# A change to a kernel

A Trainium2 kernel in raw Bass. Each change is traced through the code before it is run; then its result is given, and at the end why.

## The inputs

The reference program's inputs, by name, type and shape:

~~~text
x: float32 [8, 112, 256]
ctx_512: float32 [8, 375, 128]
L0_attn_Wih_q: float32 [1024, 256]
L0_attn_Whh_q: float32 [1024, 256]
L0_attn_b_q: float32 [1024]
L0_attn_Wih_k: float32 [1024, 256]
L0_attn_Whh_k: float32 [1024, 256]
L0_attn_b_k: float32 [1024]
L0_attn_Wq1: float32 [64, 256]
L0_attn_bq1: float32 [64]
L0_attn_Wq2: float32 [1024, 64]
L0_attn_bq2: float32 [1024]
L0_attn_Wk1: float32 [64, 256]
L0_attn_bk1: float32 [64]
L0_attn_Wk2: float32 [256, 64]
L0_attn_bk2: float32 [256]
L0_attn_Wv: float32 [256, 256]
L0_attn_bv: float32 [256]
L0_attn_Wo: float32 [256, 1024]
L0_xattn_Wq: float32 [256, 256]
L0_xattn_bq: float32 [256]
L0_xattn_Wk: float32 [128, 256]
L0_xattn_bk: float32 [256]
L0_xattn_Wv: float32 [128, 256]
L0_xattn_bv: float32 [256]
L0_ffn_w_gate: int32 [768, 256]
L0_ffn_w_up: int32 [768, 256]
L0_ffn_w_down: int32 [256, 768]
L1_attn_Wq: float32 [256, 256]
L1_attn_bq: float32 [256]
L1_attn_Wk: float32 [256, 256]
L1_attn_bk: float32 [256]
L1_attn_Wv: float32 [256, 256]
L1_attn_bv: float32 [256]
L1_attn_Wo: float32 [256, 256]
L1_attn_bo: float32 [256]
L1_xattn_Wq: float32 [256, 256]
L1_xattn_bq: float32 [256]
L1_xattn_Wk: float32 [128, 256]
L1_xattn_bk: float32 [256]
L1_xattn_Wv: float32 [128, 256]
L1_xattn_bv: float32 [256]
L1_xattn_Wo: float32 [256, 256]
L1_xattn_bo: float32 [256]
L1_ffn_gate_w: float32 [9, 256]
L1_ffn_dyn_gate_w: float32 [8, 128, 256]
L1_ffn_dyn_up_w: float32 [8, 128, 256]
L1_ffn_dyn_down_w: float32 [8, 256, 128]
L1_ffn_sh_gate_w: float32 [1, 512, 256]
L1_ffn_sh_up_w: float32 [1, 512, 256]
L1_ffn_sh_down_w: float32 [1, 256, 512]
L2_attn_Wq: float32 [256, 1024]
L2_attn_Wk: float32 [256, 512]
L2_attn_Wv: float32 [256, 512]
L2_attn_Wo: float32 [1024, 256]
L2_xattn_ln1_g: float32 [256]
L2_xattn_ln1_b: float32 [256]
L2_xattn_ln2_g: float32 [256]
L2_xattn_ln2_b: float32 [256]
L2_xattn_a1_wq: float32 [16, 256, 32]
L2_xattn_a1_wk: float32 [16, 256, 32]
L2_xattn_a1_wv: float32 [16, 256, 32]
L2_xattn_a1_li1_w: float32 [512, 256]
L2_xattn_a1_li1_b: float32 [256]
L2_xattn_a1_lnx_g: float32 [256]
L2_xattn_a1_lnx_b: float32 [256]
L2_xattn_a1_lny_g: float32 [256]
L2_xattn_a1_lny_b: float32 [256]
L2_xattn_a1_ln3_g: float32 [256]
L2_xattn_a1_ln3_b: float32 [256]
L2_xattn_a1_li2_w: float32 [256, 1024]
L2_xattn_a1_li2_b: float32 [1024]
L2_xattn_a1_li3_w: float32 [1024, 256]
L2_xattn_a1_li3_b: float32 [256]
L2_xattn_a2_wq: float32 [16, 256, 32]
L2_xattn_a2_wk: float32 [16, 128, 32]
L2_xattn_a2_wv: float32 [16, 128, 32]
L2_xattn_a2_li1_w: float32 [512, 256]
L2_xattn_a2_li1_b: float32 [256]
L2_xattn_a2_lnx_g: float32 [256]
L2_xattn_a2_lnx_b: float32 [256]
L2_xattn_a2_lny_g: float32 [128]
L2_xattn_a2_lny_b: float32 [128]
L2_xattn_a2_ln3_g: float32 [256]
L2_xattn_a2_ln3_b: float32 [256]
L2_xattn_a2_li2_w: float32 [256, 1024]
L2_xattn_a2_li2_b: float32 [1024]
L2_xattn_a2_li3_w: float32 [1024, 256]
L2_xattn_a2_li3_b: float32 [256]
L2_ffn_w1_w: float32 [1024, 256]
L2_ffn_w1_s: float32 [1024]
L2_ffn_w2_w: float32 [1024, 256]
L2_ffn_w2_s: float32 [1024]
L2_ffn_h1_w: float32 [1024, 1024]
L2_ffn_h1_s: float32 [1024]
L2_ffn_h2_w: float32 [1024, 1024]
L2_ffn_h2_s: float32 [1024]
L2_ffn_w3_w: float32 [256, 1024]
L2_ffn_w3_s: float32 [256]
L3_attn_Wp: float32 [256, 40]
L3_attn_bp: float32 [40]
L3_attn_Wv: float32 [256, 256]
L3_attn_Wo: float32 [256, 256]
L3_xattn_Wq: float32 [256, 256]
L3_xattn_Wkv: float32 [512, 128]
L3_xattn_Wo: float32 [256, 256]
L3_ffn_gate_w: float32 [1024, 256]
L3_ffn_up_w: float32 [1024, 256]
L3_ffn_down_w: float32 [256, 1024]
L3_ffn_s_in: float32 [1]
L3_ffn_s_in_down: float32 [1]
~~~

## The kernel

This version passes the check below. Parts that the changes do not touch are left out, as marked.

~~~python
import numpy as np
import concourse.bass as bass
import concourse.mybir as mybir
from concourse.alu_op_type import AluOpType as ALU
F32 = mybir.dt.float32
BF16 = mybir.dt.bfloat16
I32 = mybir.dt.int32
ACT = mybir.ActivationFunctionType
AX = mybir.AxisListType.X
P = 128
B, S, D = 8, 112, 256
T = B * S
KD = D // P
CK, CD = 375, 128
CC = 3
CR = CK // CC
HALF = B // 2
# ... lines 18 to 22 left out
    def __init__(self, nc, stack, name, step=1):
        self.sem = stack.enter_context(nc.semaphore(name))
        self.step, self.sent, self.base = step, 0, 0
    def up(self):
        self.sent += self.step
        return self.sem, self.step
    def __call__(self, n):
        return self.sem, self.base + n * self.step
    def now(self):
        return self.sem, self.sent
    def count(self):
        return (self.sent - self.base) // self.step
class Signals:
    def __init__(self, nc, stack):
        self.every = []
        def new(name):
            self.every.append(Signal(nc, stack, name))
            return self.every[-1]
        self.stage_done = new("stage_done")
        self.vstep = new("vstep")
        self.gstep = new("gstep")
        self.astep = new("astep")
        self.stat_ready = new("stat_ready")
        self.rstd_ready = new("rstd_ready")
        self.xn_ready = new("xn_ready")
        self.xT_full = new("xT_full")
        self.xT_ready = new("xT_ready")
        self.q_full = new("q_full")
        self.q_ready = new("q_ready")
# ... lines 52 to 54 left out
        self.v_full = new("v_full")
        self.v_ready = new("v_ready")
        self.sc_full = new("sc_full")
        self.masked = new("masked")
        self.nmax_ready = new("nmax_ready")
        self.exp_done = new("exp_done")
        self.pt_full = new("pt_full")
        self.pt_v = new("pt_v")
        self.pt_a = new("pt_a")
        self.val_full = new("val_full")
# ... lines 65 to 67 left out
        self.oT_ready = new("oT_ready")
        self.y_full = new("y_full")
        self.y_read = new("y_read")
# ... lines 71 to 100 left out
        self.ctx_stat = new("ctx_stat")
        self.ctx_rstd = new("ctx_rstd")
        self.cn_ready = new("cn_ready")
        self.cT_full = new("cT_full")
# ... lines 105 to 114 stand in the diff
        self.quant_ready = new("quant_ready")
        self.h_hi = new("h_hi")
        self.h_mid = new("h_mid")
        self.xw_in = new("xw_in")
        self.whh_scaled = new("whh_scaled")
        self.share_ready = new("share_ready")
        self.sums_ready = new("sums_ready")
# ... lines 122 to 129 left out
class Region:
    def __init__(self, mem, start, words):
        self.mem, self.start, self.at, self.end = mem, start, start, start + words
# ... lines 133 to 149 left out
    def take(*dims, dt=F32, parts=P):
        n = int(np.prod(dims))
        n = n if dt is not BF16 else (n + 1) // 2
        for r in regions:
            if r.at + n <= r.end:
                return r.take(*dims, dt=dt, parts=parts)
        raise AssertionError(("no room for", dims))
    return take
class Core:
    def __init__(self, nc, stack, ins, layouts, out):
        self.nc, self.stack, self.ins, self.layouts, self.out = nc, stack, ins, layouts, out
        self.s = Signals(nc, stack)
        self.landed = {}
        words = 53100
        mem = stack.enter_context(nc.sbuf_tensor("memory", [P, words], F32))
        ps = stack.enter_context(nc.psum_tensor("banks", [P, 8, 512], F32))
        self.mem, self.banks = mem, ps
        self.bank = lambda n, parts=P, cols=512: ps[0:parts, n, 0:cols]
# ... lines 168 to 174 left out
        self.A = Region(mem, whole.at, 22528)
# ... lines 176 to 179 left out
        self.packs = {}
        self.stats = self.small.take(16, parts=S)
        self.minus_half = self.small.take(1)
# ... lines 183 to 186 left out
        self.at = {}
        self.ring, self.ring_at = (), 0
    def load(self, pack, region):
        landed = Signal(self.nc, self.stack, f"{pack}_landed", 16)
        self.landed[pack] = landed
        first, arrays = region.at, {}
# ... lines 193 to 198 left out
    def fill(self, n, read):
        if n in self.bank_free:
            self.nc.tensor.wait_ge(*self.bank_free[n])
        self.bank_free[n] = read
    def next_bank(self, key, read):
        n = self.ring[self.ring_at % len(self.ring)]
        self.ring_at += 1
        self.fill(n, read)
        self.at[key] = n
        return n
    def project(self, out, weights, acts):
        n = len(weights)
        for i in range(n):
            ins = self.nc.tensor.matmul(out, weights[i], acts[i], start=i == 0, stop=i == n - 1)
        return ins
    def tp(self, out, in_):
        n = in_.shape[0]
        return self.nc.tensor.transpose(out, in_, self.ident[0:n, 0:n])
# ... lines 217 to 230 left out
class Slots:
    def __init__(self, pieces, gaps):
        self.pieces, self.gaps, self.i = pieces, gaps, 0
    def next(self):
        n, i, gaps = len(self.pieces), self.i, self.gaps
        self.i += 1
        assert self.i <= gaps, (self.i, gaps)
        return self.pieces[-(-n * i // gaps):-(-n * (i + 1) // gaps)]
def start(k):
    nc, s = k.nc, k.s
    SP, PE, A, V, G = nc.sync, nc.tensor, nc.scalar, nc.vector, nc.gpsimd
# ... lines 242 to 244 left out
    k.ident, k.causal, k.upper, k.spread = c["ident"], c["causal"], c["upper"], c["spread"]
    k.rows16, k.rows32, k.rows64 = c["rows16"], c["rows32"], c["rows64"]
    k.prefix, k.ones, k.turn8 = c["prefix"], c["ones"], c["turn8"]
# ... lines 248 to 252 left out
def norm_half_dve(k, half, src, xn, xT, before):
    nc, s, V, st = k.nc, k.s, k.nc.vector, k.stats4
# ... lines 255 to 268 left out
    for j in range(HALF // 2):
        V.wait_ge(*s.xT_full(2 * before + j + 1))
        V.tensor_copy(xT[:, :, 2 * j:2 * j + 2, :], k.bank(j, P, 2 * KD * S).rearrange(
            "p (j k s) -> p k j s", j=2, k=KD)).then_inc(*s.xT_ready.up())
def norm_half_pool(k, before):
    s, G, st = k.s, k.nc.gpsimd, k.stats4
    G.wait_ge(*s.stat_ready(before + 1))
    G.tensor_tensor(st[:, :, 9], st[:, :, 8], k.minus_half[0:S, :].broadcast_to([S, HALF]),
                    ALU.pow).then_inc(*s.rstd_ready.up())
def norm_half_pe(k, xn, before):
    s, PE = k.s, k.nc.tensor
    for j in range(HALF):
        if j % 2 == 0:
            k.fill(j // 2, s.xT_ready(2 * before + j // 2 + 1))
        PE.wait_ge(*s.xn_ready(HALF * before + j + 1))
        for t in range(KD):
            at = ((j % 2) * KD + t) * S
            ins = k.tp(k.bank(j // 2, P, 2 * KD * S)[:, at:at + S], xn[:, j, t * P:(t + 1) * P])
        if j % 2:
            ins.then_inc(*s.xT_full.up())
# ... lines 289 to 295 stand in the diff
    prologue, epilogue = (), ()
    out_tiles = KD
    key_step, v_bias, bo = 1, True, False
    def __init__(self, k):
        self.k, self.nc, self.s = k, k.nc, k.s
        self.wide = self.nk > S
        self.Q = min(4, self.H)
# ... lines 303 to 309 stand in the diff
        self.turns = -(-self.out_tiles // 4)
        self.ring = (3,) if self.wide and self.H > 1 else (1, 2, 3) if self.wide else (2, 3)
    def take_common(self, take, bufs):
        k = self.k
        self.P_both = [take(self.Q, self.nk, parts=S) for _ in range(2)]
        self.PT_both = [take(self.C, self.Q * S) for _ in range(2)]
        rows = Region(k.mem, k.small.at, 96)
        self.bufs = bufs
        for u in bufs:
            u["nmax"], u["total"], u["inv"] = (rows.take(16, parts=S) for _ in range(3))
    def order(self):
# ... lines 321 to 323 left out
        for b in range(B):
            pieces = [(kind, b - 1, i) for kind, i in self.epilogue if b > 0]
            pieces += [(kind, b + 1, i) for kind, i in self.prologue if b + 1 < B]
            slots = Slots(pieces, self.gaps)
            for g in range(self.G):
# ... lines 329 to 334 left out
                if g:
                    yield "values", b, g - 1
                yield from slots.next()
            if b + 1 < B:
                yield from self.scoring(b + 1, 0, None)
            yield "values", b, self.G - 1
            yield "divide", b, 0
# ... lines 342 to 357 stand in the diff
        return self.k.x[:, b, :]
    def wait_prologue(self, b):
        s, PE = self.s, self.nc.tensor
        PE.wait_ge(*s.qm_ready(b + 1))
        PE.wait_ge(*s.k_ready(self.k_pieces * (b + 1)))
    def pe_begin(self):
        pass
    def act_begin(self):
        pass
    def dve_begin(self):
        pass
    def pool_begin(self):
        pass
# ... lines 371 to 380 left out
    def pe(self):
        k, s, PE = self.k, self.s, self.nc.tensor
        H, Q, G, C, nk, hd = self.H, self.Q, self.G, self.C, self.nk, self.hd
        k.ring, k.ring_at = self.ring, 0
        self.pe_begin()
        for step, b, i in self.order():
# ... lines 387 to 402 left out
            elif step == "turn":
                (g, c), gi = i, b * G + i[0]
                at, rows = self.chunks[c]
                P_sb = self.P_both[gi % 2]
# ... lines 407 to 483 left out
    def pe_more(self, step, b, i, u):
        pass
    def wait_keys(self, b):
        self.nc.tensor.wait_ge(*self.s.xT_ready(b + 1))
    def key_source(self):
        return [self.xT[:, j, :] for j in range(KD)]
    def act(self):
        k, s, A = self.k, self.s, self.nc.scalar
        H, Q, G, C, nk = self.H, self.Q, self.G, self.C, self.nk
        self.act_begin()
        for step, b, i in self.order():
            u = self.bufs[b % 2]
            if step == "scores" and self.wide:
                n, gi = i, b * G + i // Q
                A.wait_ge(*s.nmax_ready(b * H + n + 1))
                if gi >= 2:
                    A.wait_ge(*s.pt_full(C * (gi - 1)))
                A.activation(self.P_both[gi % 2][:, n % Q, :], k.bank((b * H + n) % 3, S, nk), ACT.Exp,
                             bias=u["nmax"][:, n:n + 1], scale=1.0,
                             accum_out=u["total"][:, n:n + 1]).then_inc(*s.exp_done.up())
            elif step == "weigh":
# ... lines 505 to 511 stand in the diff
                    A.wait_ge(*s.pt_full(gi - 1))
                for h in range(Q):
                    A.activation(P_sb[:, h, :], src[:, h, :], ACT.Exp, bias=u["nmax"][:, n + h:n + h + 1], scale=1.0,
                                 accum_out=u["total"][:, n + h:n + h + 1]).then_inc(*s.exp_done.up())
            elif step == "turn" and i[1] == 1:
                (g, c), gi = i, b * G + i[0]
                rows = self.chunks[c][1]
                A.wait_ge(*s.pt_full(C * gi + c + 1))
                if gi >= 2:
                    A.wait_ge(*s.val_full(gi - 1))
                A.copy(self.PT_both[gi % 2][0:rows, c, :], k.bank(4 + c, rows, Q * S)).then_inc(*s.pt_a.up())
            elif step == "k":
                kT, n, t0 = u["kT"], self.key_step, i * self.key_step
                A.wait_ge(*s.k_full(self.k_pieces * b + i + 1))
                bk = k.bank(k.at["k", b, i], P, n * nk)
                if self.k_bias is None:
                    A.copy(kT[:, t0:t0 + n, :], bk.rearrange("p (t n) -> p t n", t=n)).then_inc(*s.k_ready.up())
                else:
                    for t in range(n):
                        ins = A.activation(kT[:, t0 + t, :], bk[:, t * nk:(t + 1) * nk], ACT.Identity,
                                           bias=self.k_bias[:, t0 + t:t0 + t + 1], scale=1.0)
# ... lines 533 to 535 left out
    def act_more(self, step, b, i, u):
        pass
    def dve(self):
        k, s, nc, V = self.k, self.s, self.nc, self.nc.vector
        H, Q, G, C, nk, hd = self.H, self.Q, self.G, self.C, self.nk, self.hd
        self.dve_begin()
        for step, b, i in self.order():
            u = self.bufs[b % 2]
            if step == "scores" and self.wide:
                n = i
                V.wait_ge(*s.sc_full(b * H + n + 1))
                V.tensor_reduce(u["nmax"][:, n:n + 1], k.bank((b * H + n) % 3, S, nk), AX, ALU.max,
                                negate=True).then_inc(*s.nmax_ready.up())
            elif step == "weigh":
                gi, n = b * G + i, Q * i
                P_sb = self.P_both[gi % 2]
                src = k.bank(gi % 2, S, Q * nk).rearrange("p (h k) -> p h k", h=Q)
                if self.mask is not None:
                    V.wait_ge(*s.sc_full(gi + 1))
                    if gi >= 2:
# ... lines 556 to 568 stand in the diff
                    V.wait_ge(*s.sc_full(gi + 1))
                V.tensor_reduce(u["nmax"][:, n:n + Q], src, AX, ALU.max, negate=True).then_inc(*s.nmax_ready.up())
            elif step == "turn" and i[1] != 1:
                (g, c), gi = i, b * G + i[0]
                rows, PT_sb = self.chunks[c][1], self.PT_both[gi % 2]
                pt = k.bank(4 + c if self.wide else 4 + g % 2, rows, Q * S)
                V.wait_ge(*s.pt_full(C * gi + c + 1))
                if gi >= 2:
                    V.wait_ge(*s.val_full(gi - 1))
# ... lines 578 to 584 left out
            elif step == "values" and self.spread:
                g, gi, o = i, b * G + i, self.o
                V.wait_ge(*s.val_full(gi + 1))
# ... lines 588 to 629 left out
                V.tensor_copy(self.oT[:, t0:t0 + n, :], k.bank(k.at["oT", b, i], P, n * S).rearrange(
                    "p (t s) -> p t s", t=n)).then_inc(*s.oT_ready.up())
# ... lines 632 to 653 left out
    def dve_more(self, step, b, i, u):
        pass
    def dve_query(self, b, u, ps):
        s, V = self.s, self.nc.vector
# ... lines 658 to 667 left out
        s, V = self.s, self.nc.vector
# ... lines 669 to 673 left out
        s, V, x = self.s, self.nc.vector, self.k.x[:, b, :]
# ... lines 675 to 680 left out
    def dve_stats(self, src):
        s, V, st = self.s, self.nc.vector, self.k.stats
        V.bn_stats(st[:, 0:6], src).then_inc(*s.vstep.up())
        V.wait_ge(*s.vstep.now())
        V.memset(st[:, 10:11], 0.0)
        V.bn_aggr(st[:, 6:8], st[:, 0:6]).then_inc(*s.vstep.up())
        V.wait_ge(*s.vstep.now())
        V.tensor_scalar(st[:, 8:9], st[:, 7:8], EPS, None, ALU.add).then_inc(*s.stat_ready.up())
    def dve_norm(self, src, dst):
        s, V, st = self.s, self.nc.vector, self.k.stats
        V.wait_ge(*s.rstd_ready(s.stat_ready.count()))
        return V.tensor_scalar(dst, src, st[:, 6:7], st[:, 9:10], ALU.subtract, ALU.mult)
# ... lines 693 to 695 left out
        k, s, G = self.k, self.s, self.nc.gpsimd
        self.pool_begin()
        norms = 0
        for step, b, i in self.order():
# ... lines 700 to 715 left out
    def pool_more(self, step, b, i, u):
        pass
class Tiled(Attention):
    H, nk = 16, CK
    spread = False
    second = ()
    def __init__(self, k):
        super().__init__(k)
        self.ring = (4, 5, 7)
        self.turns = 1
        self.tiles = self.H * self.hd // P
        self.par = self.hd == 16
# ... lines 728 to 731 left out
        self.R, self.inv = take(self.tiles, S), take(self.H * self.hd, parts=S)
# ... lines 733 to 741 left out
        for at, (b, g) in enumerate(groups):
# ... lines 743 to 766 left out
        rows = slice(32 * r, 32 * r + 32)
# ... lines 768 to 771 left out
        k, s, PE = self.k, self.s, self.nc.tensor
# ... lines 773 to 827 left out
        gi, n = 4 * b + i, self.head(i, r)
# ... lines 829 to 832 left out
        k, s, A = self.k, self.s, self.nc.scalar
# ... lines 834 to 860 left out
        k, s, V = self.k, self.s, self.nc.vector
# ... lines 862 to 893 left out
        s, G = self.s, self.nc.gpsimd
# ... lines 895 to 906 left out
        k, s, V = self.k, self.s, self.nc.vector
# ... lines 908 to 919 left out
        s, V = self.s, self.nc.vector
# ... lines 921 to 931 left out
        s, V = self.s, self.nc.vector
# ... lines 933 to 942 left out
        s, V = self.s, self.nc.vector
# ... lines 944 to 953 left out
    nk = S
    keep = None
    def __init__(self, k):
        super().__init__(k)
        self.ring = (6, 7)
# ... lines 959 to 961 left out
        rows = Region(k.mem, k.small.at, 96)
        self.bufs = bufs
        for u in bufs:
            u["nmax"], u["total"], u["inv"] = (rows.take(16, parts=S) for _ in range(3))
        self.R, self.inv = take(self.tiles, S), take(self.H * self.hd, parts=S)
# ... lines 967 to 995 left out
        k, s, PE = self.k, self.s, self.nc.tensor
# ... lines 997 to 1034 left out
        k, s, A = self.k, self.s, self.nc.scalar
# ... lines 1036 to 1055 left out
        k, s, V = self.k, self.s, self.nc.vector
# ... lines 1057 to 1081 left out
    def pool_more(self, step, b, i, u):
        s, G = self.s, self.nc.gpsimd
        if step == "weights" and self.keep is not None:
            G.wait_ge(*s.exp_done(16 * b + 4 * i + 4))
            G.tensor_tensor(self.P_all[:, i], self.P_all[:, i], self.keep[0:S, :].unsqueeze(1).broadcast_to([S, 4, S]),
                            ALU.mult).then_inc(*s.masked.up())
        else:
            super().pool_more(step, b, i, u)
DEPTH = 5
# ... lines 1091 to 1099 left out
        self.bias = k.load("l0a_bias", k.biases)
# ... lines 1101 to 1103 left out
        self.xn = wk.take(HALF, D, parts=S)
# ... lines 1105 to 1111 left out
        flat = k.banks.rearrange("p n c -> p (n c)")
        self.slots = [flat[:, 1024 * l + 320:1024 * l + 576].rearrange("p (s c) -> p s c", s=4) for l in range(2)]
# ... lines 1114 to 1120 left out
        k, s, PE, GT, w, whh = self.k, self.s, self.nc.tensor, self.GT, self.w, self.whh
# ... lines 1122 to 1152 left out
        k, s, A = self.k, self.s, self.nc.scalar
# ... lines 1154 to 1178 left out
        k, s, G = self.k, self.s, self.nc.gpsimd
# ... lines 1180 to 1194 left out
        k, s, V, GT = self.k, self.s, self.nc.vector, self.GT
# ... lines 1196 to 1222 left out
        s, V = self.s, self.nc.vector
# ... lines 1224 to 1228 left out
        s, V, gates, prod = self.s, self.nc.vector, self.gates[:, l], self.prod[:, l]
        V.wait_ge(*s.act_tanh(2 * t + l + 1))
        V.scalar_tensor_tensor(out=prod, in0=gates[:, 1:3, :], scalar=1.0, in1=gates[:, 0:5:4, :], op0=ALU.add,
                               op1=ALU.mult).then_inc(*s.vstep.up())
        V.wait_ge(*s.vstep.now())
        V.scalar_tensor_tensor(out=gates[:, 0], in0=prod[:, 0], scalar=0.5, in1=prod[:, 1], op0=ALU.mult,
                               op1=ALU.add).then_inc(*s.cell_ready.up())
    def dve_state(self, t, l):
        s, V = self.s, self.nc.vector
# ... lines 1238 to 1240 left out
        V.scalar_tensor_tensor(out=self.h[:, l, 0], in0=self.gates[:, l, 3], scalar=1.0, in1=self.tc[:, l], op0=ALU.add,
                               op1=ALU.mult).then_inc(*s.h_hi.up())
    def dve_middle(self, t, l):
        s, V, h, upper = self.s, self.nc.vector, self.h[:, l], self.upper[l]
# ... lines 1245 to 1247 left out
        s, V, h, upper = self.s, self.nc.vector, self.h[:, l], self.upper[l]
# ... lines 1249 to 1251 left out
    H, nk, hd = 16, S, 64
# ... lines 1253 to 1255 left out
    prologue = (("hid", 0), ("hid", 1), ("queries", 0), ("queries", 1), ("keys", 0), ("v", 0))
    epilogue = (("oT", 0), ("oT", 1), ("y", 0))
    bo = None
    def __init__(self, k, lstm):
        self.mask = k.causal
        super().__init__(k)
        self.w, self.bias, self.hs = lstm.w, lstm.bias, lstm.hs
        take = buffers(Region(k.mem, k.Bm.start, 5000), Region(k.mem, k.after_pack, k.A.start + 22528 - k.after_pack))
# ... lines 1264 to 1278 left out
    def key_source(self):
        return [self.k.xnT[:, j, self.batch, :] for j in range(KD)]
# ... lines 1281 to 1350 left out
    def pe_begin(self):
        self.nc.tensor.wait_ge(*self.k.landed["l0x"].now())
    def act_begin(self):
        self.nc.scalar.wait_ge(*self.k.landed["l0x"].now())
    def dve_begin(self):
        self.nc.vector.wait_ge(*self.k.landed["l0x"].now())
    def wait_keys(self, b):
        self.nc.tensor.wait_ge(*self.k.ctx(b + 1))
    def key_source(self):
        return [self.ctx]
# ... lines 1361 to 1368 left out
    def dve_more(self, step, b, i, u):
        s, V, x = self.s, self.nc.vector, self.k.x[:, b, :]
        if step == "add":
            V.wait_ge(*s.o_ready(b + 1))
            V.tensor_tensor(x, x, self.o, ALU.add).then_inc(*s.x_ready.up())
# ... lines 1374 to 1402 left out
    def pe_begin(self):
        self.nc.tensor.wait_ge(*self.k.landed[self.pack].now())
    def act_begin(self):
        self.nc.scalar.wait_ge(*self.k.landed[self.pack].now())
    def dve_begin(self):
        k, s, V = self.k, self.s, self.nc.vector
        V.wait_ge(*k.landed[self.pack].now())
        self.dve_parity()
# ... lines 1411 to 1413 left out
    def key_source(self):
        return [self.ctx[:, self.batch % 2, :]]
# ... lines 1416 to 1434 left out
    def pe_begin(self):
        self.nc.tensor.wait_ge(*self.k.landed["l1a"].now())
    def act_begin(self):
        self.nc.scalar.wait_ge(*self.k.landed["l1a"].now())
    def dve_begin(self):
        self.nc.vector.wait_ge(*self.k.landed["l1a"].now())
        self.dve_parity()
# ... lines 1442 to 1489 left out
    def pe_begin(self):
        self.nc.tensor.wait_ge(*self.k.landed["l2a"].now())
    def dve_begin(self):
        self.nc.vector.wait_ge(*self.k.landed["rope"].now())
# ... lines 1494 to 1528 left out
    def pool_more(self, step, b, i, u):
        s, G = self.s, self.nc.gpsimd
        if step == "rot":
            dst, slot = self.turned(u, i)
            G.wait_ge(*s.q_ready(3 * b + i + 1))
            G.tensor_tensor(dst, dst, self.tmp[:, slot], ALU.add).then_inc(*s.rot_ready.up())
# ... lines 1535 to 1542 left out
    def row(self, n):
        return self.rows[0:S, n, :]
    def pe_begin(self):
        self.nc.tensor.wait_ge(*self.k.landed["l2x"].now())
    def act_begin(self):
        self.nc.scalar.wait_ge(*self.k.landed["l2x"].now())
    def dve_begin(self):
        self.nc.vector.wait_ge(*self.k.landed["l2x"].now())
        self.nc.vector.wait_ge(*self.k.landed["l2x_rows"].now())
# ... lines 1552 to 1565 left out
    def dve_stats(self, src):
        if src is not self.xo:
            self.nc.vector.wait_ge(*self.s.xm_ready(self.s.xl_ready.count()))
        super().dve_stats(src)
# ... lines 1570 to 1650 left out
    def key_source(self):
        return [self.yT[:, j, :] for j in range(KD)]
# ... lines 1653 to 1655 left out
class L2Block2(L2Block, Tiled):
# ... lines 1657 to 1665 left out
    epilogue = (("y", 0), ("stats3", 0), ("xn3", 0), ("xT3", 0))
    def __init__(self, k):
# ... lines 1668 to 1690 left out
    def key_source(self):
        return [self.cT]
    def pe_more(self, step, b, i, u):
# ... lines 1694 to 1702 left out
    def dve_more(self, step, b, i, u):
# ... lines 1704 to 1722 left out
    def pool_more(self, step, b, i, u):
        s, G, cst = self.s, self.nc.gpsimd, self.cst
        if step == "cstat":
            G.wait_ge(*s.ctx_stat(b + 1))
            G.tensor_tensor(cst[0:CR, :, 9], cst[0:CR, :, 8], self.k.minus_half[0:CR, :].broadcast_to([CR, CC]),
                            ALU.pow).then_inc(*s.ctx_rstd.up())
        elif step == "cn":
# ... lines 1730 to 1732 left out
            for c in range(CC):
                ins = G.tensor_scalar(self.cn[0:CR, c, :], self.ctx[0:CR, c, :], cst[0:CR, c, 6:7], cst[0:CR, c, 9:10],
                                      ALU.subtract, ALU.mult)
            ins.then_inc(*s.cn_ready.up())
# ... lines 1737 to 1835 stand in the diff
        self.k, self.nc, self.s = k, k.nc, k.s
    def gated_pe(self, i, xT, wg, wu):
        k, s, PE, n = self.k, self.s, self.nc.tensor, self.tiles
        flat = [xT[:, j].rearrange("p b s -> p (b s)") for j in range(KD)]
        PE.wait_ge(*s.xT_ready(2 * i + 2))
        for t in range(n):
            bk, at = self.HALF_BANKS[t % 3], n * i + t
# ... lines 1843 to 1846 left out
    def gated_act(self, i, scale=None):
        k, s, A, n = self.k, self.s, self.nc.scalar, self.tiles
        for t in range(n):
            bk, at = self.HALF_BANKS[t % 3], n * i + t
# ... lines 1851 to 1853 left out
            if scale is None:
                A.activation(self.g_sb[:, t % 2, :], k.bank(bk, P, HT), ACT.Silu).then_inc(*s.silu_ready.up())
            else:
                A.activation(self.g_sb[:, t % 2, :], k.bank(bk, P, HT), ACT.Silu,
                             scale=scale[:, t:t + 1]).then_inc(*s.silu_ready.up())
    def gated_dve(self, i, h, scale=None):
        k, s, V, n = self.k, self.s, self.nc.vector, self.tiles
        for t in range(n):
            bk, at = self.HALF_BANKS[t % 3], n * i + t
# ... lines 1863 to 1876 left out
class L0Ffn(Gated):
    tiles = 6
    def __init__(self, k):
        super().__init__(k)
        wi = self.wi = k.packs["l0f"]
        take = buffers(k.work, k.extra, k.extra_b)
        self.xn, self.xT = take(HALF, D, parts=S), take(KD, HALF, S)
        self.h, self.g_sb = take(6, HT), take(2, HT)
        self.w = {name: wi[name].bitcast(F32) for name in ("wg", "wu", "wd")}
# ... lines 1886 to 1903 left out
    def act(self):
        s, A = self.s, self.nc.scalar
        A.wait_ge(*self.k.landed["l0f"].now())
        A.activation(self.w["wg"], self.wi["wg"], ACT.Copy, scale=1.0 / 127.0)
        A.activation(self.w["wu"], self.wi["wu"], ACT.Copy, scale=1.0 / 127.0).then_inc(*s.whh_a.up())
        for i in range(2):
            self.gated_act(i)
# ... lines 1911 to 1921 left out
    def pool(self):
        s, G = self.s, self.nc.gpsimd
        G.wait_ge(*self.k.landed["l0f"].now())
        for i in range(2):
            norm_half_pool(self.k, i)
            if i == 0:
                G.tensor_scalar(self.w["wd"], self.wi["wd"], 1.0 / 127.0, None, ALU.mult).then_inc(*s.whh_g.up())
class Chain:
    def __init__(self, k):
        self.s, self.V, self.A = k.s, k.nc.vector, k.nc.scalar
# ... lines 1932 to 1940 left out
    def copy(self, out, a):
        self.V.wait_ge(*self.s.vstep.now())
        self.V.tensor_copy(out, a).then_inc(*self.s.vstep.up())
# ... lines 1944 to 1953 left out
class L1Ffn:
    E, TOP, CAP = 8, 4, 140
    def __init__(self, k):
# ... lines 1957 to 1959 left out
        E = self.E
# ... lines 1961 to 2139 left out
    def __init__(self, k, w2, w3, b2, b3, into):
        self.k, self.nc, self.s = k, k.nc, k.s
        self.w2, self.w3, self.b2, self.b3, self.into = w2, w3, b2, b3, into
        self.h = Region(k.mem, k.a_hi.start, 8192).take(8, HT)
# ... lines 2144 to 2181 left out
    def __init__(self, k):
        super().__init__(k)
        self.w = k.packs["l2f"]
        take = buffers(k.b_hi, k.work)
        self.h1, self.h2 = take(8, HT), take(8, HT)
        self.g_sb, self.xn, self.y_sb = take(2, HT), take(HALF, D, parts=S), take(D, parts=S)
        self.four = FourBitWeights(k, take)
# ... lines 2189 to 2282 left out
class FourBitWeights:
    NAMES = ("gate", "up", "down")
    TURNS = [("gate", o) for o in range(8)] + [("up", o) for o in range(8)] + [("down", 0), ("down", 1)]
    def __init__(self, k, take):
        self.k, self.nc, self.s = k, k.nc, k.s
        self.ident16 = take(P, dt=BF16)
        self.y, self.t, self.sc = take(2048), take(2048), take(3, P)
        self.big, self.top = take(3), take(3)
# ... lines 2291 to 2316 left out
    def pool(self):
        G, s = self.nc.gpsimd, self.s
        G.wait_ge(*s.rows_ready(1))
        G.partition_all_reduce(self.top, self.big, P, bass.bass_isa.ReduceOp.max).then_inc(*s.gstep.up())
# ... lines 2321 to 2333 left out
    def bank(self, n, name):
        it = self.tiles[name]
        return self.k.banks[:, 6 + n % 2, :].bitcast(BF16)[:, 0:it * P].rearrange("p (n r) -> p n r", n=it)
# ... lines 2337 to 2348 left out
    def act(self, t):
        k, s, A = self.k, self.s, self.nc.scalar
        for n in self.turns(t):
            name, o = self.TURNS[n]
            A.wait_ge(*s.tp16_full(n + 1))
            A.copy(k.turned4[name][:, :, o * P:(o + 1) * P], self.bank(n, name)).then_inc(*s.tp16_done.up())
class L3Ffn:
# ... lines 2356 to 2368 left out
    def order(self):
# ... lines 2370 to 2393 left out
    def dve(self):
        k, s, V, st, w = self.k, self.s, self.nc.vector, self.k.stats4, self.w
        V.tensor_copy(self.ident16, k.ident).then_inc(*s.wq_ready.up())
        for step, i in self.order():
# ... lines 2398 to 2408 left out
            elif step == "rows":
                V.wait_ge(*s.rstd_ready(i + 1))
                for j in range(HALF):
                    V.tensor_scalar(self.xn[:, j, :], k.x[:, i * HALF + j, :], st[:, j, 6:7], st[:, j, 9:10],
                                    ALU.subtract, ALU.mult).then_inc(*s.vstep.up())
# ... lines 2414 to 2423 left out
            elif step == "sum":
                V.wait_ge(*s.down_full(i + 1))
                V.scalar_tensor_tensor(out=k.x[:, i, :], in0=k.bank(6 + i % 2, S, D), scalar=self.inv[0:S, 2:3],
                                       in1=k.x[:, i, :], op0=ALU.mult, op1=ALU.add).then_inc(*s.y_read.up())
    def dve_four(self, n, src, gs):
        k, s, V = self.k, self.s, self.nc.vector
        y, t, sc = self.y[n % 2], self.t[n % 2], self.sc[n % 2]
        if n >= 2:
            V.wait_ge(*s.quant_ready(n - 1))
# ... lines 2433 to 2439 stand in the diff
        n = 0
        for step, i in self.order():
# ... lines 2442 to 2451 stand in the diff
                                ALU.mult).then_inc(*s.quant_ready.up())
                n += 1
    def turned(self, bank):
        return self.k.banks[:, bank, :].bitcast(BF16)[:, 0:8 * S].rearrange("p (n r) -> p n r", n=8)
    def pe(self):
        k, s, PE, wT = self.k, self.s, self.nc.tensor, self.wT
        PE.wait_ge(*s.wq_ready(1))
        n = 0
        for step, i in self.order():
# ... lines 2461 to 2463 left out
            elif step == "gate":
                half, j0 = divmod(i, HALF)
                PE.wait_ge(*s.xT_ready(half + 1))
# ... lines 2467 to 2487 left out
    def act(self):
        k, s, A = self.k, self.s, self.nc.scalar
        n = 0
        for step, i in self.order():
# ... lines 2492 to 2496 left out
            elif step == "gate":
# ... lines 2498 to 2500 left out
                A.activation(self.sg.rearrange("p (h n) -> p h n", h=2), k.banks[0:S, 0:2, :], ACT.Silu,
                             scale=self.inv[0:S, 0:1]).then_inc(*s.silu_ready.up())
# ... lines 2503 to 2590 left out
def lay_out(i):
    f = lambda name: np.asarray(i[name])
    def inout(w):
        return w.reshape(-1, P, w.shape[1]).transpose(1, 0, 2)
    def col(b):
        return b.reshape(-1, P).T
    def row(b):
        return np.broadcast_to(b[None, :], (P, b.shape[0]))
    def pad(a):
        return np.concatenate([a, np.zeros((P - a.shape[0],) + a.shape[1:], a.dtype)], 0)
# ... lines 2601 to 2605 left out
    c32 = lambda a: np.ascontiguousarray(a, np.float32)
# ... lines 2607 to 2618 left out
    order = [1, 0, 3, 2]
# ... lines 2620 to 2675 left out
    l2 = lambda n: f(f"L2_ffn_{n}")
    packs["l2f"] = {"w1": inout(l2("w1_w").T), "w2": inout(l2("w2_w").T), "h1": inout(l2("h1_w").T),
                    "w3": inout(l2("w3_w").T)}
    packs["l2f2"] = {"h2": inout(l2("h2_w").T)}
# ... lines 2680 to 2687 stand in the diff
                    "wo": inout(f("L3_xattn_Wo").T)}
    natural = lambda w: w.reshape(-1, P, w.shape[1]).transpose(1, 0, 2)
    packs["l3f"] = {"gate": natural(f("L3_ffn_gate_w")), "up": natural(f("L3_ffn_up_w")),
                    "down": natural(f("L3_ffn_down_w")),
                    "s_in": row(np.concatenate([f("L3_ffn_s_in"), f("L3_ffn_s_in_down")]))}
# ... lines 2693 to 2712 left out
~~~

## The check

Each version is built for the chip and then run in the instruction-level simulator with its race detector on. The run must end, and the outputs must be finite and agree with the reference within bounds. A version can fail by a data race, a semaphore race, a deadlock, NaN or inf, wrong values, a read of memory that it has not written, or a refusal by the build. The simulator fills memory that was never written with NaN and refuses most reads of bytes that still belong to an earlier tile.

## Change 1, to the kernel above

~~~diff
--- before.py
+++ after.py
@@ -105,10 +105,9 @@
         self.cT_ready = new("cT_ready")
         self.path_full = new("path_full")
         self.path_ready = new("path_ready")
-        self.right_v = new("right_v")
-        self.right_g = new("right_g")
-        self.agree_full = new("agree_full")
-        self.agree_read = new("agree_read")
+        self.feat_ready = new("feat_ready")
+        self.feat_full = new("feat_full")
+        self.masked_g = new("masked_g")
         self.wq_ready = new("wq_ready")
         self.tp16_full = new("tp16_full")
         self.tp16_done = new("tp16_done")
@@ -289,7 +288,7 @@
 class Attention:
     H, nk, hd = 16, S, 16
     mask = keepT = None
-    agree = spread = False
+    spread = False
     o_banks = (7,)
     share = 1.0
     near = False
@@ -303,7 +302,7 @@
         self.G = self.H // self.Q
         self.chunks = CHUNKS if self.wide else [(0, self.nk)]
         self.C = len(self.chunks)
-        in_scores = self.Q - 1 if self.wide else 4 if self.agree else 1
+        in_scores = self.Q - 1 if self.wide else 1
         self.gaps = (in_scores + self.C + 2) * self.G - in_scores - 1
         self.per_bank = 512 // self.hd
         self.divides = 1 if self.spread else -(-self.H // self.per_bank)
@@ -342,16 +341,10 @@
         for kind, i in self.epilogue:
             yield kind, B - 1, i
     def scoring(self, b, g, slots):
-        if self.agree:
-            for d in range(DEPTH - 1, -1, -1):
-                yield "agree", b, (g, d)
-                if d and slots:
-                    yield from slots.next()
-        else:
-            for h in range(self.Q):
-                yield "scores", b, self.Q * g + h
-                if slots and h < self.Q - 1 and (self.wide or h == self.Q // 2 - 1):
-                    yield from slots.next()
+        for h in range(self.Q):
+            yield "scores", b, self.Q * g + h
+            if slots and h < self.Q - 1 and (self.wide or h == self.Q // 2 - 1):
+                yield from slots.next()
         if not self.wide:
             yield "weigh", b, g
     def source(self, b):
@@ -505,7 +498,7 @@
                 gi, n = b * G + i, Q * i
                 P_sb = self.P_both[gi % 2]
                 src = k.bank(gi % 2, S, Q * nk).rearrange("p (h k) -> p h k", h=Q)
-                if self.mask is not None or self.agree:
+                if self.mask is not None:
                     src = P_sb
                 A.wait_ge(*s.nmax_ready(gi + 1))
                 if gi >= 2:
@@ -556,13 +549,6 @@
                         V.wait_ge(*s.pt_full(gi - 1))
                     V.tensor_tensor(P_sb, src, self.mask[0:S, :].unsqueeze(1).broadcast_to([S, Q, nk]),
                                     ALU.add).then_inc(*s.masked.up())
-                    V.wait_ge(*s.masked(gi + 1))
-                    src = P_sb
-                elif self.agree:
-                    V.wait_ge(*s.agree_read(DEPTH * (gi + 1)))
-                    V.scalar_tensor_tensor(out=P_sb, in0=P_sb, scalar=1.0 / DEPTH,
-                                           in1=k.causal[0:S, :].unsqueeze(1).broadcast_to([S, Q, S]),
-                                           op0=ALU.mult, op1=ALU.add).then_inc(*s.masked.up())
                     V.wait_ge(*s.masked(gi + 1))
                     src = P_sb
                 else:
@@ -1737,99 +1723,181 @@
         else:
             super().pool_more(step, b, i, u)
 class L3Attn(Attention):
-    H, nk, hd = 8, S, 32
-    agree, spread = True, True
-    prologue = (("stats", 0), ("xn", 0), ("xT", 0), ("paths", 0), ("right", 0), ("v", 0))
-    epilogue = (("oT", 0), ("y", 0))
-    bo = v_bias = None
-    R = 8 * DEPTH
-    AGREE_BANKS = (0, 1, 6)
+    SLOT = (("stats", 0), ("feats", 2), ("values", 3), ("xn", 0), ("paths", 1), ("v", 1), ("scores", 2), ("divide", 3),
+            ("features", 1), ("xT", 0), ("y", 3), ("mask", 2))
+    H, F = 8, 2 ** DEPTH
     def __init__(self, k):
-        super().__init__(k)
-        w = self.w = k.packs["l3a"]
+        self.k, self.nc, self.s = k, k.nc, k.s
+        self.w = k.packs["l3a"]
         take = buffers(k.work, k.extra)
-        self.xn, self.xT = take(D, parts=S), take(KD, S)
-        self.o, self.oT, self.bp = take(D, parts=S), take(KD, S), take(1)
-        self.take_common(take, [dict(left=take(S), right=take(self.R, S), v=take(1, D, parts=S)) for _ in range(2)])
-        self.w_v, self.w_out = w["wv"], w["wo"]
-    def pe_begin(self):
-        PE = self.nc.tensor
-        PE.wait_ge(*self.k.landed["l3a"].now())
-    def act_begin(self):
-        self.nc.scalar.wait_ge(*self.s.wq_ready(1))
-    def pool_begin(self):
-        self.nc.gpsimd.wait_ge(*self.s.wq_ready(1))
-    def dve_begin(self):
-        s, V = self.s, self.nc.vector
-        V.wait_ge(*self.k.landed["l3a"].now())
-        V.tensor_scalar(self.bp, self.w["bp"], 0.5, None, ALU.mult)
-        for u in self.bufs:
-            V.memset(u["left"], 0.0)
-            V.memset(u["right"], 0.0).then_inc(*s.vstep.up())
-        V.wait_ge(*s.vstep.now())
-        for u in self.bufs:
-            V.memset(u["left"][64:65, :], 1.0)
-            ins = V.memset(u["right"][64:65], 0.5)
-        ins.then_inc(*s.wq_ready.up())
-        V.wait_ge(*s.wq_ready(1))
-    def pe_more(self, step, b, i, u):
-        k, s, PE = self.k, self.s, self.nc.tensor
-        if step == "paths":
-            PE.wait_ge(*s.xT_ready(b + 1))
-            bank = k.next_bank(("paths", b), s.path_ready(b + 1))
-            k.project(k.bank(bank, self.R, S), [self.w["wp"][:, j, :] for j in range(KD)],
-                      self.key_source()).then_inc(*s.path_full.up())
-        elif step == "agree":
-            g, d = i
-            at = d * self.H + 4 * g
-            n = DEPTH * (b * self.G + g) + DEPTH - 1 - d
-            PE.wait_ge(*s.path_ready(b + 1))
-            if g == 0:
-                PE.wait_ge(*s.right_v(b + 1))
-            else:
-                PE.wait_ge(*s.right_g(b + 1))
-            bank = self.AGREE_BANKS[d % 3]
-            k.fill(bank, s.agree_read(n + 1))
-            PE.matmul(k.bank(bank, S, 4 * S), u["left"], u["right"][:, at:at + 4, :], start=True,
-                      stop=True).then_inc(*s.agree_full.up())
-    def act_more(self, step, b, i, u):
+        self.xn = [take(D, parts=S) for _ in range(2)]
+        self.xT = [take(KD, S) for _ in range(2)]
+        self.t = [take(DEPTH, self.H, parts=S) for _ in range(2)]
+        self.feat = [take(self.H, self.F, parts=S) for _ in range(2)]
+        self.kT = [take(KD, S) for _ in range(2)]
+        self.q = [take(KD, S) for _ in range(2)]
+        self.v = [take(D, parts=S) for _ in range(3)]
+        self.PT = [take(4, KD, S, parts=S) for _ in range(2)]
+        self.R, self.oT = take(KD, S), [take(KD, S) for _ in range(2)]
+        self.ring = (4, 5, 7)
+    def order(self):
+        for n in range(B + 3):
+            for step, lag in self.SLOT:
+                if 0 <= n - lag < B:
+                    yield step, n - lag
+    def pe(self):
+        k, s, PE, w = self.k, self.s, self.nc.tensor, self.w
+        k.ring, k.ring_at = self.ring, 0
+        PE.wait_ge(*k.landed["l3a"].now())
+        for step, b in self.order():
+            i = b % 2
+            if step == "xT":
+                PE.wait_ge(*s.xn_ready(b + 1))
+                bank = k.next_bank(("xT", b), s.xT_ready(b + 1))
+                for t in range(KD):
+                    ins = k.tp(k.bank(bank, P, KD * S)[:, t * S:(t + 1) * S], self.xn[i][:, t * P:(t + 1) * P])
+                ins.then_inc(*s.xT_full.up())
+            elif step == "paths":
+                PE.wait_ge(*s.xT_ready(b + 1))
+                out = k.bank(k.next_bank(("paths", b), s.path_ready(b + 1)), S, self.H * DEPTH)
+                for j in range(KD):
+                    PE.matmul(out, self.xT[i][:, j, :], w["wp"][:, j, :], start=j == 0, stop=False)
+                PE.matmul(out, k.ones[0:1, :], w["bp"][0:1, :], start=False, stop=True).then_inc(*s.path_full.up())
+            elif step == "v":
+                bank = k.next_bank(("v", b), s.v_ready(b + 1))
+                k.project(k.bank(bank, S, D), [self.xT[i][:, j, :] for j in range(KD)],
+                          [w["wv"][:, j, :] for j in range(KD)]).then_inc(*s.v_full.up())
+            elif step == "feats":
+                PE.wait_ge(*s.feat_ready(b + 1))
+                bank = k.next_bank(("feats", b), s.q_ready(b + 1))
+                flat = self.feat[i].rearrange("p h f -> p (h f)")
+                for t in range(KD):
+                    ins = k.tp(k.bank(bank, P, KD * S)[:, t * S:(t + 1) * S], flat[:, t * P:(t + 1) * P])
+                ins.then_inc(*s.feat_full.up())
+            elif step == "scores":
+                PE.wait_ge(*s.q_ready(b + 1))
+                for r in range(4):
+                    k.fill(r, s.exp_done(b + 1))
+                for t in range(KD):
+                    for r in range(4):
+                        rows = slice(32 * r, 32 * r + 32)
+                        ins = PE.matmul(k.bank(r, S, KD * S)[:, t * S:(t + 1) * S], self.kT[i][rows, t, :],
+                                        self.q[i][rows, t, :], start=True, stop=True)
+                ins.then_inc(*s.sc_full.up())
+            elif step == "values":
+                PE.wait_ge(*s.v_ready(b + 1))
+                PE.wait_ge(*s.masked(b + 1))
+                PE.wait_ge(*s.masked_g(b + 1))
+                k.fill(6, s.oT_ready(b + 1))
+                for t in range(KD):
+                    for r in range(4):
+                        out = k.banks[32 * r:32 * r + 32, 6, 0:2 * KD * S]
+                        at = P * t + 32 * r
+                        PE.matmul(out[:, t * S:(t + 1) * S], self.v[b % 3][:, at:at + 32], self.PT[i][:, r, t, :],
+                                  start=True, stop=True)
+                for t in range(KD):
+                    for r in range(4):
+                        out = k.banks[32 * r:32 * r + 32, 6, 0:2 * KD * S]
+                        ins = PE.matmul(out[:, (KD + t) * S:(KD + t + 1) * S], k.ones[0:S, 0:32],
+                                        self.PT[i][:, r, t, :], start=True, stop=True)
+                ins.then_inc(*s.val_full.up())
+            elif step == "y":
+                PE.wait_ge(*s.oT_ready(b + 1))
+                bank = k.next_bank(("y", b), s.y_read(b + 1))
+                k.project(k.bank(bank, S, D), [self.oT[i][:, j, :] for j in range(KD)],
+                          [w["wo"][:, j, :] for j in range(KD)]).then_inc(*s.y_full.up())
+    def act(self):
         k, s, A = self.k, self.s, self.nc.scalar
-        if step == "paths":
-            A.wait_ge(*s.path_full(b + 1))
-            A.activation(u["left"][0:self.R, :], k.bank(k.at["paths", b], self.R, S), ACT.Tanh,
-                         bias=self.bp[0:self.R, :], scale=0.5).then_inc(*s.path_ready.up())
-    def dve_more(self, step, b, i, u):
+        A.wait_ge(*k.landed["l3a"].now())
+        for step, b in self.order():
+            i = b % 2
+            if step == "xT":
+                A.wait_ge(*s.xT_full(b + 1))
+                if b >= 2:
+                    A.wait_ge(*s.v_full(b - 1))
+                A.copy(self.xT[i].rearrange("p j s -> p (j s)"),
+                       k.bank(k.at["xT", b], P, KD * S)).then_inc(*s.xT_ready.up())
+            elif step == "paths":
+                A.wait_ge(*s.path_full(b + 1))
+                if b >= 2:
+                    A.wait_ge(*s.feat_ready(b - 1))
+                A.activation(self.t[i].rearrange("p e h -> p (e h)"), k.bank(k.at["paths", b], S, self.H * DEPTH),
+                             ACT.Tanh, bias=0.0, scale=0.5).then_inc(*s.path_ready.up())
+            elif step == "feats":
+                A.wait_ge(*s.feat_full(b + 1))
+                if b >= 2:
+                    A.wait_ge(*s.sc_full(b - 1))
+                bk = k.bank(k.at["feats", b], P, KD * S)
+                A.copy(self.kT[i].rearrange("p t s -> p (t s)"), bk)
+                A.activation(self.q[i].rearrange("p t s -> p (t s)"), bk, ACT.Copy, bias=0.0,
+                             scale=self.w["coef"][:, 0:1]).then_inc(*s.q_ready.up())
+            elif step == "scores":
+                A.wait_ge(*s.sc_full(b + 1))
+                if b >= 2:
+                    A.wait_ge(*s.val_full(b - 1))
+                A.activation(self.PT[i].rearrange("p r t s -> p r (t s)"), k.banks[0:S, 0:4, 0:KD * S], ACT.Exp,
+                             bias=0.0, scale=1.0).then_inc(*s.exp_done.up())
+    def dve(self):
         k, s, V = self.k, self.s, self.nc.vector
-        if step == "right":
-            V.wait_ge(*s.path_ready(b + 1))
-            self.rights(V, u, 0).then_inc(*s.right_v.up())
-        elif step == "agree":
-            (g, d), gi = i, b * self.G + i[0]
-            n = DEPTH * gi + DEPTH - 1 - d
-            P_sb = self.P_both[gi % 2]
-            part = k.bank(self.AGREE_BANKS[d % 3], S, 4 * S).rearrange("p (h s) -> p h s", h=4)
-            V.wait_ge(*s.agree_full(n + 1))
-            if d == DEPTH - 1:
-                if gi >= 2:
-                    V.wait_ge(*s.pt_full(gi - 1))
-                V.tensor_copy(P_sb, part).then_inc(*s.agree_read.up())
-            else:
-                V.wait_ge(*s.agree_read(n))
-                V.scalar_tensor_tensor(out=P_sb, in0=P_sb, scalar=1.0, in1=part, op0=ALU.add,
-                                       op1=ALU.mult).then_inc(*s.agree_read.up())
-    def rights(self, engine, u, g):
-        for d in range(DEPTH):
-            at = d * self.H + 4 * g
-            ins = engine.tensor_tensor(u["right"][0:self.R, at:at + 4, :],
-                                       u["left"][0:self.R, :].unsqueeze(1).broadcast_to([self.R, 4, S]),
-                                       self.w["half_eye"][0:self.R, at:at + 4].unsqueeze(2).broadcast_to(
-                                           [self.R, 4, S]), ALU.mult)
-        return ins
-    def pool_more(self, step, b, i, u):
-        s, G = self.s, self.nc.gpsimd
-        if step == "right":
-            G.wait_ge(*s.path_ready(b + 1))
-            self.rights(G, u, 1).then_inc(*s.right_g.up())
+        for step, b in self.order():
+            i = b % 2
+            if step == "stats":
+                self.dve_stats(k.x[:, b, :])
+            elif step == "xn":
+                if b >= 2:
+                    V.wait_ge(*s.xT_full(b - 1))
+                self.dve_norm(k.x[:, b, :], self.xn[i]).then_inc(*s.xn_ready.up())
+            elif step == "v":
+                V.wait_ge(*s.v_full(b + 1))
+                if b >= 3:
+                    V.wait_ge(*s.val_full(b - 2))
+                V.tensor_copy(self.v[b % 3], k.bank(k.at["v", b], S, D)).then_inc(*s.v_ready.up())
+            elif step == "divide":
+                V.wait_ge(*s.val_full(b + 1))
+                if b >= 2:
+                    V.wait_ge(*s.y_full(b - 1))
+                bk = k.bank(6, P, 2 * KD * S).rearrange("p (n s) -> p n s", n=2 * KD)
+                V.reciprocal(self.R, bk[:, KD:2 * KD, :]).then_inc(*s.vstep.up())
+                V.wait_ge(*s.vstep.now())
+                V.tensor_tensor(self.oT[i], bk[:, 0:KD, :], self.R, ALU.mult).then_inc(*s.oT_ready.up())
+            elif step == "y":
+                V.wait_ge(*s.y_full(b + 1))
+                x = k.x[:, b, :]
+                V.tensor_tensor(x, x, k.bank(k.at["y", b], S, D), ALU.add).then_inc(*s.y_read.up())
+            elif step == "mask":
+                V.wait_ge(*s.exp_done(b + 1))
+                self.mask_rows(V, i, 0).then_inc(*s.masked.up())
+    def mask_rows(self, engine, i, r):
+        rows = self.PT[i][:, r:r + 2].rearrange("p r t s -> p (r t) s")
+        return engine.tensor_tensor(rows, rows, self.k.prefix[0:S, :].unsqueeze(1).broadcast_to([S, 2 * KD, S]),
+                                    ALU.mult)
+    def pool(self):
+        k, s, G = self.k, self.s, self.nc.gpsimd
+        for feat in self.feat:
+            G.memset(feat[:, :, 0:1], 1.0).then_inc(*s.gstep.up())
+        G.wait_ge(*s.gstep.now())
+        for step, b in self.order():
+            i = b % 2
+            if step == "stats":
+                G.wait_ge(*s.stat_ready(b + 1))
+                G.tensor_tensor(k.stats[:, 9:10], k.stats[:, 8:9], k.minus_half[0:S, :],
+                                ALU.pow).then_inc(*s.rstd_ready.up())
+            elif step == "features":
+                G.wait_ge(*s.path_ready(b + 1))
+                if b >= 2:
+                    G.wait_ge(*s.feat_full(b - 1))
+                feat, t = self.feat[i], self.t[i]
+                for e in range(DEPTH):
+                    n = 2 ** e
+                    ins = G.tensor_tensor(feat[:, :, n:2 * n], feat[:, :, 0:n],
+                                          t[:, e, :].unsqueeze(2).broadcast_to([S, self.H, n]), ALU.mult)
+                    if e < DEPTH - 1:
+                        ins.then_inc(*s.gstep.up())
+                        G.wait_ge(*s.gstep.now())
+                ins.then_inc(*s.feat_ready.up())
+            elif step == "mask":
+                G.wait_ge(*s.exp_done(b + 1))
+                self.mask_rows(G, i, 2).then_inc(*s.masked_g.up())
 class Gated:
     HALF_BANKS = (0, 2, 4)
     def __init__(self, k):
@@ -2433,7 +2501,7 @@
         four_bit_scales(k, src, gs, sc)
         four_bit_sums(k, src, y, t, sc)
         V.wait_ge(*s.vstep.now())
-        V.memset(k.stats[:, 10:11], 0.0).then_inc(*s.sums_ready.up())
+        V.tensor_tensor(y, y, t, ALU.subtract).then_inc(*s.sums_ready.up())
     def pool(self):
         k, s, G, st = self.k, self.s, self.nc.gpsimd, self.k.stats4
         b3 = lambda a: a.rearrange("p (n k) -> p n k", k=16)
@@ -2442,10 +2510,8 @@
             if step == "norms":
                 norm_half_pool(k, i)
             elif step in ("rows", "hidden"):
-                y, t, sc = self.y[n % 2], self.t[n % 2], self.sc[n % 2]
+                y, sc = self.y[n % 2], self.sc[n % 2]
                 G.wait_ge(*s.sums_ready(n + 1))
-                G.tensor_tensor(y, y, t, ALU.subtract).then_inc(*s.gstep.up())
-                G.wait_ge(*s.gstep.now())
                 if n >= 2:
                     G.wait_ge(*s.tp16_full(n - 1))
                 G.tensor_tensor(b3(self.values[n % 2]), b3(y), sc[:, 1].unsqueeze(2).broadcast_to([S, self.HID // 16, 16]),
@@ -2680,8 +2746,11 @@
     packs["l2f_scales"] = {"s1": col(l2("w1_s")), "s2": col(l2("w2_s")), "h1s": col(l2("h1_s")),
                            "h2s": col(l2("h2_s")), "s3": row(l2("w3_s"))}
     by_depth = lambda w: w.reshape(-1, 8, 5).transpose(0, 2, 1).reshape(-1, 40)
-    packs["l3a"] = {"wp": inout(by_depth(f("L3_attn_Wp"))), "bp": pad(by_depth(f("L3_attn_bp")[None])[0][:, None]),
-                    "half_eye": pad(c32(0.5 * np.eye(40))),
+    subset = np.arange(P) % 2 ** DEPTH
+    depths = np.arange(1, DEPTH + 1)
+    coef = np.where(subset[:, None] < 2 ** depths, 0.5 ** depths, 0.0).sum(1, keepdims=True) / DEPTH
+    packs["l3a"] = {"wp": inout(by_depth(f("L3_attn_Wp"))), "bp": row(by_depth(f("L3_attn_bp")[None])[0]),
+                    "coef": c32(coef),
                     "wv": inout(f("L3_attn_Wv")), "wo": inout(f("L3_attn_Wo"))}
     wkv = f("L3_xattn_Wkv")
     packs["l3x"] = {"wq": inout(f("L3_xattn_Wq").T), "wk": inout(wkv[0:D].T), "wv": inout(wkv[D:2 * D].T),
~~~

### Trace

1. The hunks in order.
   - Signals: `right_v/right_g/agree_full/agree_read` go; `feat_ready/feat_full/masked_g` come.
   - Attention: the `agree` flag, its gap count, its `scoring` branch and its ACT and DVE branches go.
   - L3Attn: rewritten with its own `order`, `pe`, `act`, `dve`, `pool`; banks 0-3 for scores, 6 for values, ring (4,5,7) for the rest.
   - L3Ffn: `y - t` moves from Pool to DVE.
   - lay_out: `bp` becomes a row, `half_eye` becomes `coef` [128,1].

2. Attention removals. With `agree` False the kept branch of `scoring` is the same code, and `in_scores` is again `Q-1` or 1. The only printed reader of the old names was the old L3Attn. Other blocks are unchanged.

3. Space. New words per partition: xn 512, xT 448, t 80, feat 512, kT 448, q 448, v 768, PT 1792, R 224, oT 448, in all 5680. The old `right` pair alone took 2·40·112 = 8960 from the same regions. It fits.

4. Arithmetic. The old code built a0(1+a1(1+...))/5 with a = (1+t·t')/2. Expanded, subset f has weight sum of 0.5^d over d with f < 2^d, divided by 5, which is `coef`. Pool doubles `feat[:, :, n:2n] = feat[:, :, 0:n]·t[e]`, n = 1..16, so all 32 columns are written. Flat index h·32+f puts f at partition p % 32 after the transpose, as `subset` says. The bias is now added before `scale=0.5`, equal to the former halved bias. Scores stay within about 0 to 1, so Exp without a maximum is safe.

5. Head layout. Row tile r, tile t is head 4t+r. `v[..., 128t+32r : +32]` is that head, and the output lands at partitions 32r, tile t, as `wo` expects. PT is [key, r, t, query]; the sum through `ones` runs over keys. Bank 6 uses 4·112 = 448 words of 512. Each score bank uses 224.

6. Can row tiles collide in PSUM? The Trainium skill's PSUM page warns that different row tiles may not write one bank at once. Here row tile r writes `k.bank(r, ...)`, one bank each, and both t of that r stay in the same row tile. The values matmuls use column tiles in different quadrants of bank 6, which that page permits. Each is a closed group, so a later `start=True` clears bits and loses no data.

7. Bank reuse. Per slot n the ring order is feats(n-2), paths(n-1), v(n-1), xT(n), y(n-3). In a middle slot, three uses back: feats waits `v_ready` of the last slot, paths waits the last `xT_ready`, v waits the last `y_read`, xT waits this slot's `q_ready`, y waits this slot's `path_ready`. Each signal is raised by the last reader of that bank. For kT and q, `q_ready` follows the plain `A.copy` on the FIFO ACT queue. Banks 0-3 wait `exp_done(b)`; bank 6 waits `oT_ready(b)`, raised after both DVE reads.

8. SBUF reuse at b=2.
   - xn: `xT_full(1)`, transpose of batch 0 done.
   - xT: `v_full(1)`; paths(0) precedes v(0) on PE and matmuls complete in order.
   - t: `feat_ready(1)`. feat: `feat_full(1)`. kT/q: `sc_full(1)`.
   - PT: `val_full(1)`. oT: `y_full(1)`.
   - v has three buffers: b=3 waits `val_full(1)`.
   
   Is the single R safe? Reciprocal(b+1) waits `val_full(b+2)`. That values step first waited on `oT_ready(b+1)`, raised by the multiply that read R. The chain closes it. At b=7 the same forms hold with counts 6 and 7.

9. Deadlock, slot 3. PE: feats(1) needs features(1) from slot 2; values(0) needs both masks from slot 2; paths(2) needs xT(2) from slot 2; v(2); scores(1) needs ACT feats(1), first in ACT's slot; xT(3) needs DVE xn(3), which needs Pool stats(3) and old counts; y(0) needs divide(0), after DVE v(2), whose matmul precedes it on PE. Pool features(2) needs ACT paths(2), after feats(1), whose matmuls precede. ACT scores(1) precedes ACT xT(3) and needs PE scores(1), ahead of PE xT(3). Every arrow points back. Slots 0-2 and 8-10 only drop steps.

10. Same-engine Pool hazards. The memsets end with `G.wait_ge(*s.gstep.now())`, and each doubling below the last waits on gstep before the next reads. The last raises `feat_ready`. Could the memsets overwrite bytes of the preceding stage? They wait on nothing, and the stage boundary is left out. `L3Ffn.dve` also opens with an unwaited write, so a boundary is plausible, though unprinted.

11. Masks. DVE takes r 0-1, Pool r 2-3 after `exp_done`, and values waits `masked` and `masked_g`. The halves are disjoint. The right multiplier must be 1 for key ≤ query in [key, query]. `k.prefix` suits that if it is an inclusive prefix-sum matrix of width S; a strict one would make query 0 divide by zero. Its definition is left out. Likewise `k.ones[0:1, :]` must be S columns wide for an S-partition output; also left out. Printed lines contradict neither.

12. Operands. Pool touches only SBUF. `divide` multiplies one PSUM operand by SBUF R. `coef` as a per-partition scale on Copy is the scale operand that the Trainium skill's ScalarE page describes, and `Silu` already takes one here. `coef` and `wp` are read after `landed["l3a"]`; DVE and Pool read nothing of that pack.

13. L3Ffn. `V.wait_ge(*s.vstep.now())` precedes `y - t`, and `sums_ready` now means y is final. Pool no longer reads t. Reuse of y and sc is held by `quant_ready(n-1)`, raised by Pool's later read. The dropped gstep pair covered only the moved subtraction. The dropped `k.stats` memset had no data purpose here.

14. Weighing: no printed fault. The riskiest new access is `values` reading PT, masked in place by two engines; the waits on `masked(b+1)` and `masked_g(b+1)` close it. The remaining risk is the unprinted width and diagonal of `k.prefix`, the width of `k.ones`, and the stage boundary. The version is expected to pass.

Verdict before the run: it passes the check (chance of passing: 82 in 100).

### Result

The version passed the check. It also gave the right result on a Trainium2 chip.

## Why change 1 passed

A near version was refused by the build:

~~~text
AssertionError: tensor_tensor: in0 and in1 cannot both be in PSUM; an instruction reads at most one non-scalar input from PSUM (copy one to SBUF first)
  line 2650, in build: run_stage(k, name)
  line 2639, in run_stage: L3Attn(k).run()
  line 370, in run: self.dve()
  line 1860, in dve: V.tensor_tensor(self.oT[i], bk[:, 0:KD, :], bk[:, KD:2 * KD, :], ALU.divide).then_inc(*s.oT_ready.up())
~~~

From that version to this one:

~~~diff
--- before.py
+++ after.py
@@ -1739,5 +1739,5 @@
         self.v = [take(D, parts=S) for _ in range(3)]
         self.PT = [take(4, KD, S, parts=S) for _ in range(2)]
-        self.oT = [take(KD, S) for _ in range(2)]
+        self.R, self.oT = take(KD, S), [take(KD, S) for _ in range(2)]
         self.ring = (4, 5, 7)
     def order(self):
@@ -1858,5 +1858,7 @@
                     V.wait_ge(*s.y_full(b - 1))
                 bk = k.bank(6, P, 2 * KD * S).rearrange("p (n s) -> p n s", n=2 * KD)
-                V.tensor_tensor(self.oT[i], bk[:, 0:KD, :], bk[:, KD:2 * KD, :], ALU.divide).then_inc(*s.oT_ready.up())
+                V.reciprocal(self.R, bk[:, KD:2 * KD, :]).then_inc(*s.vstep.up())
+                V.wait_ge(*s.vstep.now())
+                V.tensor_tensor(self.oT[i], bk[:, 0:KD, :], self.R, ALU.mult).then_inc(*s.oT_ready.up())
             elif step == "y":
                 V.wait_ge(*s.y_full(b + 1))
~~~

The place where this could most easily break is `divide`. Numerators and sums share bank 6: `bk[:, 0:KD, :]` and `bk[:, KD:2 * KD, :]` are both PSUM.

The near version gave both to one `V.tensor_tensor(..., ALU.divide)`. The build refused it with "in0 and in1 cannot both be in PSUM". The Trainium skill's PSUM page gives the chip's side: a VectorE instruction may take at most one tensor input from PSUM, and a second is read as zeros with no error. This near version on a chip: not run.

The passing version splits the step. `V.reciprocal(self.R, bk[:, KD:2 * KD, :])` reads one PSUM operand into SBUF, and `V.tensor_tensor(self.oT[i], bk[:, 0:KD, :], self.R, ALU.mult)` reads one PSUM and one SBUF operand. `R` costs 2·112 = 224 words.

The split creates a read-after-write on VectorE. `.then_inc(*s.vstep.up())` and `V.wait_ge(*s.vstep.now())` order it. The skill's VectorE page says the drain does not make that safe. The version without this wait: not run.

The single `R` is safe across batches. Reciprocal of batch b+1 waits `val_full(b + 2)`, and that `values` step first waited, through the entry `oT_ready(b + 1)` that `k.fill` had stored for bank 6 at batch b, for the multiply that last read `R`.

The trace in hindsight. The forecast was right. Step 12 closes the operand rule with "multiplies one PSUM operand by SBUF R", and step 8 closes the reuse of `R`. The wait between reciprocal and multiply is never examined.

Step 2 is false: "The only printed reader of the old names was the old L3Attn". The removed `elif self.agree` branch of `Attention.dve` also waited, on `agree_read(DEPTH * (gi + 1))`.

Step 8 ends with a wrong count: "At b=7 the same forms hold with counts 6 and 7". The waits of the form b - 1 have count 6, but the `v` wait is `val_full(b - 2)`, which is count 5, and the reciprocal waits `val_full(8)`. The waits themselves are right.

Steps 10 and 11 rest on left-out lines: the stage boundary, `k.prefix` and the width of `k.ones`. The right results in the simulator and on the chip settle the mask's diagonal and the width; the boundary raised no race in the simulator. In step 13 the purpose of the dropped `k.stats` memset is a guess.

To carry over. When a change normalises results that still lie in PSUM, check that each VectorE instruction takes at most one tensor input from PSUM. If an SBUF temporary is added for this, check the wait between its write and its read, and what holds the next write back.
